# Building the bf16 identity and the two causal masks on GpSimd instead of loading them as inputs

A Trainium2 kernel in raw Bass, reviewed for correctness before it was run.

## The reference

~~~python
import numpy as np
import jax
import jax.numpy as jnp
def _softmax(x, axis=-1):
    return jax.nn.softmax(x, axis=axis)
def _gelu(x):
    return jax.nn.gelu(x, approximate=True)
def _silu(x):
    return jax.nn.silu(x)
def _sigmoid(x):
    return jax.nn.sigmoid(x)
def _layernorm(x, axis=-1, eps=1e-05):
    m = jnp.mean(x, axis=axis, keepdims=True)
    v = jnp.var(x, axis=axis, keepdims=True)
    return (x - m) / jnp.sqrt(v + eps)
def _scatter_add(tgt, idx, src, axis=0):
    return tgt.at[idx].add(src)
def _segment_sum(src, seg, n):
    return jax.ops.segment_sum(src, seg, n)
kernel_name = 'mk_decoder_preln_d1_seqx_r4_3774bc'
def setup_inputs(seed: int=0):
    np.random.seed(seed)
    _w = jnp.asarray
    def _rec_inputs():
        import jax
        import jax.numpy as jnp
        _rk = jax.random.key(seed)
        x = 4.136e-05 + 0.9999 * jax.random.normal(jax.random.fold_in(_rk, 1), (4, 512, 512), jnp.float32)
        _lenS = 512 - jax.random.randint(jax.random.fold_in(_rk, 7), (4,), 0, max(1, 512 // 4) + 1, jnp.int32)
        _lenS2 = 512 - jax.random.randint(jax.random.fold_in(_rk, 8), (4,), 0, max(1, 512 // 4) + 1, jnp.int32)
        _ctx_1024P = jax.random.normal(jax.random.fold_in(_rk, 11), (4, 16, 256), jnp.float32)
        _ctx_1024c = jax.random.dirichlet(jax.random.fold_in(_rk, 511), 0.3 * jnp.ones((16,), jnp.float32), (4, 512))
        _ctx_1024t = jnp.einsum('bsk,bkd->bsd', _ctx_1024c, _ctx_1024P)
        _ctx_1024t = _ctx_1024t * jax.lax.rsqrt(jnp.mean(jnp.square(_ctx_1024t)) + 1e-12) * 0.953939
        ctx_1024 = -0.000292821 + 1.00034 * (_ctx_1024t + 0.3 * jax.random.normal(jax.random.fold_in(_rk, 611), (4, 512, 256), jnp.float32))
        return (x, ctx_1024)
    x, ctx_1024 = _rec_inputs()
    def _L0_attn_setup():
        import jax, jax.numpy as jnp
        import numpy as np
        import math
        D = 512
        NH = 16
        HD = D // NH
        def rotary_apply(x, cos, sin):
            d = x.shape[-1]
            x1, x2 = (x[..., :d // 2], x[..., d // 2:])
            c, s = (cos[..., :d // 2], sin[..., :d // 2])
            return jnp.concatenate([x1 * c - x2 * s, x2 * c + x1 * s], axis=-1)
        key = jax.random.key(seed)
        k1, k2, k3 = jax.random.split(key, 3)
        x = jax.random.normal(k1, (2, 512, D), dtype=jnp.float32)
        w_qkv = jax.random.normal(k2, (D, 3 * D), dtype=jnp.float32) * (1.0 / math.sqrt(D))
        w_o = jax.random.normal(k3, (D, D), dtype=jnp.float32) * (1.0 / math.sqrt(D))
        return {'x': x, 'w_qkv': w_qkv, 'w_o': w_o}
    _L0_attn_all = _L0_attn_setup()
    _L0_attn_in = {k: v for k, v in _L0_attn_all.items() if k in ('w_qkv', 'w_o')}
    del _L0_attn_all
    def _L0_xattn_setup():
        import jax, jax.numpy as jnp
        import numpy as np
        import math
        B, L, DM = (2, 512, 256)
        DS, DC, EXP = (16, 4, 2)
        DI = EXP * DM
        DR = math.ceil(DM / 16)
        DT_MIN, DT_MAX, DT_FLOOR = (0.001, 0.1, 0.0001)
        def _ssm_forward(hidden_states, z, in_proj_w, conv_w, conv_b, x_proj_w, dt_proj_w, dt_proj_b, A_log, D):
            b = hidden_states.shape[0]
            x = jnp.einsum('ed,bld->bel', in_proj_w, hidden_states)
            xp = jnp.pad(x, ((0, 0), (0, 0), (DC - 1, 0)))
            xc = jax.lax.conv_general_dilated(xp, conv_w[:, None, :], window_strides=(1,), padding='VALID', dimension_numbers=('NCH', 'OIH', 'NCH'), feature_group_count=DI)
            u = jax.nn.silu(xc + conv_b[None, :, None])
            x_dbl = jnp.einsum('ke,bel->bkl', x_proj_w, u)
            dt_lo = x_dbl[:, :DR]
            Bm = x_dbl[:, DR:DR + DS]
            Cm = x_dbl[:, DR + DS:]
            delta = jax.nn.softplus(jnp.einsum('er,brl->bel', dt_proj_w, dt_lo) + dt_proj_b[None, :, None])
            A = -jnp.exp(A_log)
            def step(state, xs):
                d_t, B_t, C_t, u_t = xs
                dA = jnp.exp(d_t[..., None] * A)
                state = state * dA + (d_t * u_t)[..., None] * B_t[:, None, :]
                y_t = jnp.einsum('ben,bn->be', state, C_t)
                return (state, y_t)
            xs = (jnp.moveaxis(delta, -1, 0), jnp.moveaxis(Bm, -1, 0), jnp.moveaxis(Cm, -1, 0), jnp.moveaxis(u, -1, 0))
            state0 = jnp.zeros((b, DI, DS), delta.dtype)
            _, ys = jax.lax.scan(step, state0, xs)
            y = jnp.moveaxis(ys, 0, -1)
            y = y + D[None, :, None] * u
            y = y * jax.nn.silu(z)
            return jnp.swapaxes(y, 1, 2)
        key = jax.random.key(seed)
        ks = jax.random.split(key, 8)
        hidden_states = jax.random.normal(ks[0], (B, L, DM), jnp.float32)
        z = jax.random.normal(ks[1], (B, DI, L), jnp.float32)
        in_proj_w = jax.random.normal(ks[2], (DI, DM), jnp.float32) * DM ** (-0.5)
        conv_w = jax.random.normal(ks[3], (DI, DC), jnp.float32) * DC ** (-0.5)
        conv_b = jnp.zeros((DI,), jnp.float32)
        x_proj_w = jax.random.normal(ks[4], (DR + 2 * DS, DI), jnp.float32) * DI ** (-0.5)
        dt_std = DR ** (-0.5)
        dt_proj_w = jax.random.uniform(ks[5], (DI, DR), jnp.float32, -dt_std, dt_std)
        dt = jnp.exp(jax.random.uniform(ks[6], (DI,), jnp.float32) * (math.log(DT_MAX) - math.log(DT_MIN)) + math.log(DT_MIN))
        dt = jnp.clip(dt, DT_FLOOR)
        dt_proj_b = dt + jnp.log(-jnp.expm1(-dt))
        A_log = jnp.log(jnp.broadcast_to(jnp.arange(1, DS + 1, dtype=jnp.float32), (DI, DS)))
        D = jnp.ones((DI,), jnp.float32)
        return dict(hidden_states=hidden_states, z=z, in_proj_w=in_proj_w, conv_w=conv_w, conv_b=conv_b, x_proj_w=x_proj_w, dt_proj_w=dt_proj_w, dt_proj_b=dt_proj_b, A_log=A_log, D=D)
    _L0_xattn_all = _L0_xattn_setup()
    _L0_xattn_in = {k: v for k, v in _L0_xattn_all.items() if k in ('in_proj_w', 'conv_w', 'conv_b', 'x_proj_w', 'dt_proj_w', 'dt_proj_b', 'A_log', 'D')}
    del _L0_xattn_all
    def _L0_ffn_setup():
        import jax, jax.numpy as jnp
        import numpy as np
        EPS = 1e-06
        Q_B = 128.0
        def layer_norm(x):
            mean = jnp.mean(x, axis=-1, keepdims=True)
            var = jnp.var(x, axis=-1, keepdims=True)
            return (x - mean) / jnp.sqrt(var + EPS)
        def absmax_quant(x):
            gamma = jnp.max(jnp.abs(x), axis=-1, keepdims=True)
            x_hat = jnp.clip(x * Q_B / gamma, -Q_B + EPS, Q_B - EPS)
            return x_hat * gamma / Q_B
        def ternarize_weights(w):
            gamma = jnp.mean(jnp.abs(w))
            return jnp.sign(jnp.round(w / (gamma + EPS))) * gamma
        def bitlinear(x, w):
            xn = layer_norm(x)
            x_hat = xn + jax.lax.stop_gradient(absmax_quant(xn) - xn)
            w_hat = w + jax.lax.stop_gradient(ternarize_weights(w) - w)
            return jnp.einsum('bsd,od->bso', x_hat, w_hat)
        key = jax.random.key(seed)
        k1, k2, k3 = jax.random.split(key, 3)
        B, S, D = (4, 512, 512)
        x = jax.random.normal(k1, (B, S, D), dtype=jnp.float32)
        w_fc = jax.random.normal(k2, (4 * D, D), dtype=jnp.float32) / np.sqrt(D)
        w_proj = jax.random.normal(k3, (D, 4 * D), dtype=jnp.float32) / np.sqrt(4 * D)
        return {'x': x, 'w_fc': w_fc, 'w_proj': w_proj}
    _L0_ffn_all = _L0_ffn_setup()
    _L0_ffn_in = {k: v for k, v in _L0_ffn_all.items() if k in ('w_fc', 'w_proj')}
    del _L0_ffn_all
    return {'x': x, 'ctx_1024': ctx_1024, 'L0_attn_w_qkv': _L0_attn_in['w_qkv'], 'L0_attn_w_o': _L0_attn_in['w_o'], 'L0_xattn_in_proj_w': _L0_xattn_in['in_proj_w'], 'L0_xattn_conv_w': _L0_xattn_in['conv_w'], 'L0_xattn_conv_b': _L0_xattn_in['conv_b'], 'L0_xattn_x_proj_w': _L0_xattn_in['x_proj_w'], 'L0_xattn_dt_proj_w': _L0_xattn_in['dt_proj_w'], 'L0_xattn_dt_proj_b': _L0_xattn_in['dt_proj_b'], 'L0_xattn_A_log': _L0_xattn_in['A_log'], 'L0_xattn_D': _L0_xattn_in['D'], 'L0_ffn_w_fc': _L0_ffn_in['w_fc'], 'L0_ffn_w_proj': _L0_ffn_in['w_proj']}
def reference(x, ctx_1024, L0_attn_w_qkv, L0_attn_w_o, L0_xattn_in_proj_w, L0_xattn_conv_w, L0_xattn_conv_b, L0_xattn_x_proj_w, L0_xattn_dt_proj_w, L0_xattn_dt_proj_b, L0_xattn_A_log, L0_xattn_D, L0_ffn_w_fc, L0_ffn_w_proj):
    import jax
    import jax.numpy as jnp
    def _L0_attn_ref(x, w_qkv, w_o):
        import jax, jax.numpy as jnp
        import numpy as np
        import math
        D = 512
        NH = 16
        HD = D // NH
        def rotary_apply(x, cos, sin):
            d = x.shape[-1]
            x1, x2 = (x[..., :d // 2], x[..., d // 2:])
            c, s = (cos[..., :d // 2], sin[..., :d // 2])
            return jnp.concatenate([x1 * c - x2 * s, x2 * c + x1 * s], axis=-1)
        B, T, _ = x.shape
        qkv = (x @ w_qkv).reshape(B, T, 3, NH, HD)
        q, k, v = (qkv[:, :, 0], qkv[:, :, 1], qkv[:, :, 2])
        inv_freq = 1.0 / 10000.0 ** (jnp.arange(0, HD, 2, dtype=jnp.float32) / HD)
        t = jnp.arange(T, dtype=jnp.float32)
        freqs = jnp.outer(t, inv_freq)
        emb = jnp.concatenate([freqs, freqs], axis=-1)
        cos = jnp.cos(emb)[None, None]
        sin = jnp.sin(emb)[None, None]
        q = rotary_apply(jnp.transpose(q, (0, 2, 1, 3)), cos, sin)
        k = rotary_apply(jnp.transpose(k, (0, 2, 1, 3)), cos, sin)
        v = jnp.transpose(v, (0, 2, 1, 3))
        scores = jnp.einsum('bhqd,bhkd->bhqk', q, k) / math.sqrt(HD)
        causal = jnp.tril(jnp.ones((T, T), dtype=bool))
        scores = jnp.where(causal, scores, -jnp.inf)
        attn = jax.nn.softmax(scores, axis=-1)
        out = jnp.einsum('bhqk,bhkd->bhqd', attn, v)
        out = jnp.transpose(out, (0, 2, 1, 3)).reshape(B, T, D)
        return out @ w_o
    def _L0_xattn_ref(hidden_states, z, in_proj_w, conv_w, conv_b, x_proj_w, dt_proj_w, dt_proj_b, A_log, D):
        import jax, jax.numpy as jnp
        import numpy as np
        import math
        B, L, DM = (2, 512, 256)
        DS, DC, EXP = (16, 4, 2)
        DI = EXP * DM
        DR = math.ceil(DM / 16)
        DT_MIN, DT_MAX, DT_FLOOR = (0.001, 0.1, 0.0001)
        def _ssm_forward(hidden_states, z, in_proj_w, conv_w, conv_b, x_proj_w, dt_proj_w, dt_proj_b, A_log, D):
            b = hidden_states.shape[0]
            x = jnp.einsum('ed,bld->bel', in_proj_w, hidden_states)
            xp = jnp.pad(x, ((0, 0), (0, 0), (DC - 1, 0)))
            xc = jax.lax.conv_general_dilated(xp, conv_w[:, None, :], window_strides=(1,), padding='VALID', dimension_numbers=('NCH', 'OIH', 'NCH'), feature_group_count=DI)
            u = jax.nn.silu(xc + conv_b[None, :, None])
            x_dbl = jnp.einsum('ke,bel->bkl', x_proj_w, u)
            dt_lo = x_dbl[:, :DR]
            Bm = x_dbl[:, DR:DR + DS]
            Cm = x_dbl[:, DR + DS:]
            delta = jax.nn.softplus(jnp.einsum('er,brl->bel', dt_proj_w, dt_lo) + dt_proj_b[None, :, None])
            A = -jnp.exp(A_log)
            def step(state, xs):
                d_t, B_t, C_t, u_t = xs
                dA = jnp.exp(d_t[..., None] * A)
                state = state * dA + (d_t * u_t)[..., None] * B_t[:, None, :]
                y_t = jnp.einsum('ben,bn->be', state, C_t)
                return (state, y_t)
            xs = (jnp.moveaxis(delta, -1, 0), jnp.moveaxis(Bm, -1, 0), jnp.moveaxis(Cm, -1, 0), jnp.moveaxis(u, -1, 0))
            state0 = jnp.zeros((b, DI, DS), delta.dtype)
            _, ys = jax.lax.scan(step, state0, xs)
            y = jnp.moveaxis(ys, 0, -1)
            y = y + D[None, :, None] * u
            y = y * jax.nn.silu(z)
            return jnp.swapaxes(y, 1, 2)
        return _ssm_forward(hidden_states, z, in_proj_w, conv_w, conv_b, x_proj_w, dt_proj_w, dt_proj_b, A_log, D)
    def _L0_ffn_ref(x, w_fc, w_proj):
        import jax, jax.numpy as jnp
        import numpy as np
        EPS = 1e-06
        Q_B = 128.0
        def layer_norm(x):
            mean = jnp.mean(x, axis=-1, keepdims=True)
            var = jnp.var(x, axis=-1, keepdims=True)
            return (x - mean) / jnp.sqrt(var + EPS)
        def absmax_quant(x):
            gamma = jnp.max(jnp.abs(x), axis=-1, keepdims=True)
            x_hat = jnp.clip(x * Q_B / gamma, -Q_B + EPS, Q_B - EPS)
            return x_hat * gamma / Q_B
        def ternarize_weights(w):
            gamma = jnp.mean(jnp.abs(w))
            return jnp.sign(jnp.round(w / (gamma + EPS))) * gamma
        def bitlinear(x, w):
            xn = layer_norm(x)
            x_hat = xn + jax.lax.stop_gradient(absmax_quant(xn) - xn)
            w_hat = w + jax.lax.stop_gradient(ternarize_weights(w) - w)
            return jnp.einsum('bsd,od->bso', x_hat, w_hat)
        h = bitlinear(x, w_fc)
        h = jax.nn.gelu(h, approximate=False)
        return bitlinear(h, w_proj)
    x = x + _L0_attn_ref(_layernorm(x, axis=-1), L0_attn_w_qkv, L0_attn_w_o)
    x = x + _L0_xattn_ref(ctx_1024, _layernorm(x, axis=-1), L0_xattn_in_proj_w, L0_xattn_conv_w, L0_xattn_conv_b, L0_xattn_x_proj_w, L0_xattn_dt_proj_w, L0_xattn_dt_proj_b, L0_xattn_A_log, L0_xattn_D)
    x = x + _L0_ffn_ref(_layernorm(x, axis=-1), L0_ffn_w_fc, L0_ffn_w_proj)
    return x
_drawn_inputs = setup_inputs
def setup_inputs(seed=0):
    import zlib
    import numpy as np
    out = dict(_drawn_inputs(seed))
    spreads = {'L0_xattn_conv_b': (0.0, 0.1), 'L0_xattn_D': (1.0, 0.2)}
    factors = {'L0_xattn_dt_proj_w': 5.392}
    for name, (base, spread) in spreads.items():
        noise = np.random.default_rng([zlib.crc32(name.encode()), seed]).standard_normal(out[name].shape)
        drawn = base * np.exp(spread * noise) if base else spread * noise
        out[name] = jnp.asarray(drawn.astype(out[name].dtype))
    for name, factor in factors.items():
        out[name] = (out[name] * factor).astype(out[name].dtype)
    return out
~~~

## The kernel before

This version passed the check below.

Parts that the change does not touch are left out, as marked.

~~~python
from contextlib import ExitStack
import concourse.bass as bass
from concourse import mybir
F32 = mybir.dt.float32
F32R = mybir.dt.float32r
BF16 = mybir.dt.bfloat16
ALU = mybir.AluOpType
ACT = mybir.ActivationFunctionType
AX = mybir.AxisListType
P = 128
B, L, DM = 4, 512, 512
NH, HD = 16, 32
HALF = HD // 2
DC, DS, DR, TAPS = 256, 16, 16, 4
FF = 4 * DM
LT = L // P
ET = DM // P
KD = DM // P
KC = DC // P
FT = FF // P
SCALE = float(HD) ** -0.5
EPS = 1e-5
EPS_Q = 1e-6
Q_B = 128.0
SLOTS = B * 8
SUBS = 4
CH = 256
XF = 5
P_AT = [0, 512, 1024, 896]
P_W = 1280
def schedule():
    chunk = [0]
    def used():
        chunk[0] += 1
        return chunk[0] - 1
    def release(c):
        return ("wload", c + 2)
    def qk(b, n):
        c = used()
        yield ("rot", b, n, c)
        yield release(c)
    out = [("wload", 0), ("wload", 1), ("xload", 0, 0), ("xload", 0, 1), ("cload", 0)]
    for t in (0, 1):
        out += [("ln1a", 0, t)]
    for et in range(ET):
        out += [("inproj", 0, et)]
    out += [("ln1b", 0, 0), ("ln1b", 0, 1), ("xload", 0, 2), ("xload", 0, 3), ("xproj", 0)]
    out += [("bcload", 0, 0, k) for k in range(SUBS)]
    out += [("ln1a", 0, 2), ("ln1a", 0, 3), ("ln1b", 0, 2), ("ln1b", 0, 3)]
    out += [("dt", 0, 0), ("delta", 0, 0)]
    for n in range(4):
        out += list(qk(0, n))
        out += [("lo", 0, n)]
        if n == 1:
            out += [("stack", 0)]
    out += [("dt", 0, 1), ("delta", 0, 1), ("dt", 0, 2), ("delta", 0, 2)]
    c = used()
    out += [("v", 0, 0, 0, c), ("v", 0, 0, 1, c), release(c)]
    out += [("exp", 0), ("dbu", 0)]
# ... lines 60 to 158 left out
SCHEDULE = schedule()
# ... lines 160 to 169 left out
CHUNK = chunk_contents()
# ... lines 171 to 182 left out
TASK, FREED = bank_tasks()
SCRATCH = {x[:3]: n for n, x in enumerate(x for x in SCHEDULE if x[0] in ("rot", "dt"))}
def scratch_after(item):
    return SCRATCH[item] + 1
def layer_kernel(nc, t_in, out):
    sems = {}
    with ExitStack() as ctx:
        base = [(nc.sbuf_base + 31) // 32 * 32]
        def sb(name, shape, dt=F32):
            size = 4 if dt in (F32, F32R) else 2
            n = size
            for d in shape[1:]:
                n *= d
            at = base[0]
            base[0] += (n + 31) // 32 * 32
            assert base[0] <= nc.sbuf_usable_end, (name, base[0], nc.sbuf_usable_end)
            return nc.alloc_sbuf_tensor_at(name, shape, dt, offset=at)
        def sem(name):
            sems[name] = ctx.enter_context(nc.semaphore(name))
            return sems[name]
        ident = sb("ident", [P, P])
        ones = sb("ones", [P, P])
        neg_half = sb("neg_half", [P, 4])
        phase_base = base[0]
        ident_b = sb("ident_b", [P, P], BF16)
        mask_qk = sb("mask_qk", [P, P], BF16)
        mask_kq = sb("mask_kq", [P, P], BF16)
        pick = sb("pick", [2, 2, P], F32R)
        pick_f = sb("pick_f", [2, 2, P])
        cos = sb("cos", [P, L])
        sin = sb("sin", [P, L])
        in_w = sb("in_w", [P, KC, DM])
        xp_w = sb("xp_w", [P, ET, DR + 2 * DS])
        dt_w = sb("dt_w", [DR, DM])
        small = sb("small", [P, ET, TAPS + 3 + DS])
        conv_w = small[:, :, 0:TAPS]
        conv_b = small[:, :, TAPS:TAPS + 1]
        dt_b = small[:, :, TAPS + 1:TAPS + 2]
        d_skip = small[:, :, TAPS + 2:TAPS + 3]
        a_log = small[:, :, TAPS + 3:]
        a_neg = sb("a_neg", [P, ET, DS])
        x_in = sb("x_in", [P, 2, DM])
# ... lines 225 to 255 left out
        gate = sb("gate", [P, L])
        base[0] = phase_base
        stage = sb("stage", [P, 2, KD * FF])
        low = sb("low", [P, 2, FF], BF16)
# ... lines 260 to 264 left out
        nthr = sb("nthr", [P, 2])
        base[0] -= 0
        act_base = phase_base
        end = base[0]
        base[0] = act_base
        xf = sb("xf", [P, XF, DM])
        xq = sb("xq", [P, 2, DM])
# ... lines 272 to 280 left out
        y_out = sb("y_out", [P, 2, DM])
        assert base[0] <= phase_base + 2 * KD * FF * 4
        ps = ctx.enter_context(nc.psum_tensor("ps", [P, 8, 512], F32))
        M = [ps[:, 0, :], ps[:, 1, :]]
        S_B = ps[:, 2, :]
        T_B = [ps[:, 3, :], ps[:, 4, :]]
        O_B, Z_B = ps[:, 5, :], ps[:, 6, :]
        Y_B = ps[:, 7, :]
        qk_d = nc.dram_tensor("qk_d", [B, 2, NH, 4, HALF, L], F32, kind="Internal").ap()
        bc_d = nc.dram_tensor("bc_d", [B, 2 * DS, L], F32, kind="Internal").ap()
        x2_d = nc.dram_tensor("x2_d", [B, LT, P, DM], F32, kind="Internal").ap()
# ... lines 292 to 300 left out
        x2_stored = sem("x2_stored")
        pool_set = sem("pool_set")
        a_exp = sem("a_exp")
        a_ready = sem("a_ready")
# ... lines 305 to 327 left out
        t_full = sem("t_full")
        p_ready = sem("p_ready")
        pv_done = sem("pv_done")
        norm_done = sem("norm_done")
        ln2_var = sem("ln2_var")
        ln2_rstd = sem("ln2_rstd")
        ln2_ready = sem("ln2_ready")
        gate_ready = sem("gate_ready")
        gated = sem("gated")
        act_own = sem("act_own")
        dve_own = sem("dve_own")
        fw_in = [sem("fw_in0"), sem("fw_in1")]
        wsum_ready = sem("wsum_ready")
        wsum_act = sem("wsum_act")
        wtot_full = sem("wtot_full")
        tern_done = sem("tern_done")
        xf_in = [sem(f"xf_in{i}") for i in range(XF)]
        fx_var = sem("fx_var")
        fx_pow = sem("fx_pow")
        xq_done = sem("xq_done")
        tr_full = sem("tr_full")
        tr_hi = sem("tr_hi")
        tr_free = sem("tr_free")
        fc_full = sem("fc_full")
        gelu_done = sem("gelu_done")
        fh_var = sem("fh_var")
        fh_pow = sem("fh_pow")
        fh_nmr = sem("fh_nmr")
        hn_done = sem("hn_done")
        hq_done = sem("hq_done")
        proj_full = sem("proj_full")
        y_ready = sem("y_ready")
        y_stored = [sem("y_stored0"), sem("y_stored1")]
        CONSTS = [
            (ident, t_in["ident"]), (ident_b, t_in["ident_b"]), (mask_qk, t_in["mask_qk"]),
            (mask_kq, t_in["mask_kq"]), (pick_f, t_in["pick"]), (in_w, t_in["in_w"]), (small, t_in["small"]),
            (xp_w, t_in["xp_w"]), (dt_w, t_in["dt_w"]), (cos, t_in["cos"]), (sin, t_in["sin"]),
        ]
        ALL_CONSTS = 16 * len(CONSTS)
        def sub(j):
            return j // 32, j // 16 % 2, j // 4 % 4, j % 4
        def freed(eng, n):
            if n >= 2:
                who, count = FREED[n - 2]
                eng.wait_ge(m_free[who], count)
        def emptied(eng, n):
            who, count = FREED[n]
            eng.wait_ge(m_free[who], count)
        class Own:
            def __init__(self, eng, s):
                self.eng, self.s, self.n = eng, s, 0
            def done(self, ins):
                ins.then_inc(self.s, 1)
                self.n += 1
            def settle(self):
                self.eng.wait_ge(self.s, self.n)
        S_UNITS = [[(0, 3, 0)], [(0, 2, 0), (0, 0, 384)], [(1, 3, 0)], [(1, 2, 0), (1, 0, 384)],
                   [(0, 1, 0), (1, 1, 256)]]
        T_UNITS = [[(0, 0, 0)], [(0, 1, 0), (0, 3, 384)], [(1, 0, 0)], [(1, 1, 0), (1, 3, 384)],
                   [(0, 2, 0), (1, 2, 256)]]
        block = ctx.enter_context(nc.Block())
        @block.sync
        def _(sp):
            for dst, src in CONSTS:
                sp.dma_start(dst[:], src).then_inc(consts_in, 16)
            for kind, *a in SCHEDULE:
                if kind == "wload":
                    c, = a
                    if c >= 2:
                        user = max(TASK[x[:4] if x[0] == "v" else x[:3]] + (x[0] == "rot")
# ... lines 398 to 400 left out
                        sp.wait_ge(m_full, user + 1)
                    sp.dma_start(w_ring[:, c % 2], t_in["w_attn"][CHUNK[c]]).then_inc(w_in[c % 2], 16)
                elif kind == "xload":
                    b, t = a
                    i = LT * b + t
                    if i >= 2:
                        sp.wait_ge(m_full, TASK["ln1b", (i - 2) // LT, (i - 2) % LT] + 1)
                    sp.dma_start(x_in[:, i % 2], t_in["x"][b, t]).then_inc(x_in_s[i % 2], 16)
                elif kind == "cload":
                    b, = a
                    if b:
                        sp.wait_ge(m_full, TASK["inproj", b - 1, ET - 1] + 1)
                    sp.dma_start(ctx_in[:], t_in["ctx"][b]).then_inc(ctx_in_s, 16)
                elif kind == "lo":
                    b, n = a
# ... lines 416 to 423 left out
                elif kind == "bcload":
# ... lines 425 to 427 left out
                    if n:
                        sp.wait_ge(ch_done, 16 * (n - 1) + 12 + k + 1)
                    for tile, row in ((b_bc, 0), (c_bc, DS)):
                        r = row + 8 * half + 2 * k
                        src = bc_d[b, r:r + 2, :].rearrange("a n -> (a n)").partition_broadcast(P)
                        sp.dma_start(tile[:, 2 * k:2 * k + 2, :].rearrange("p a n -> p (a n)"), src)\
# ... lines 434 to 447 left out
                elif kind == "resid":
                    b, = a
                    if b:
                        sp.wait_ge(x2_stored, 16 * b)
                    sp.dma_start(xr[:], t_in["x"][b].rearrange("t p n -> p t n")).then_inc(resid_in, 16)
                elif kind == "x2store":
                    b, = a
                    emptied(sp, TASK["yt", b, ET - 1])
                    sp.dma_start(x2_d[b].rearrange("t p n -> p t n"), xr[:]).then_inc(x2_stored, 16)
            sp.wait_ge(x2_stored, 16 * B)
            sp.wait_ge(y_done, SUBS * SLOTS)
            sp.wait_ge(p_ready, 5 * SLOTS)
            sp.wait_ge(norm_done, SLOTS // 2)
            sp.wait_ge(gated, B * ET)
            for n, w in enumerate(("w_fc", "w_pr")):
                sp.dma_start(stage[:, n, :], t_in[w]).then_inc(fw_in[n], 16)
            sp.wait_ge(tern_done, 16)
            for t in range(B * LT):
                if t >= XF:
                    sp.wait_ge(y_ready, t - XF + 1)
                sp.dma_start(xf[:, t % XF, :], x2_d[t // LT, t % LT]).then_inc(xf_in[t % XF], 16)
                if t >= XF:
                    d = t - XF
                    sp.dma_start(out[d // LT, d % LT], y_out[:, d % 2, :]).then_inc(y_stored[d % 2], 16)
            for t in range(B * LT - XF, B * LT):
                sp.wait_ge(y_ready, t + 1)
                sp.dma_start(out[t // LT, t % LT], y_out[:, t % 2, :]).then_inc(y_stored[t % 2], 16)
            for n in range(2):
                sp.wait_ge(y_stored[n], 16 * B * LT // 2)
        @block.gpsimd
        def _(pool):
            for ap, value in ((ones[:], 1.0), (neg_half[:], -0.5), (x_pad[:, 0:TAPS - 1], 0.0),
                              (da[:, :, :, 0:1], 0.0)):
                nc.gpsimd.memset(ap, value).then_inc(pool_set, 1)
            pool.wait_ge(pool_set, 4)
            for kind, *a in SCHEDULE:
                if kind == "dbu":
                    j, = a
                    b, half, et, k = sub(j)
                    pool.wait_ge(du_ready, ET * b + et + 1)
                    pool.wait_ge(bc_in[k], 32 * (2 * b + half + 1))
                    if j >= 3:
                        pool.wait_ge(y_done, j - 2)
                    nc.gpsimd.tensor_tensor(hb[:, j % 3], du[:, et, :].unsqueeze(1).to_broadcast([P, 2, L]),
                                            b_bc[:, 2 * k:2 * k + 2, :], ALU.mult).then_inc(dbu_ready, 1)
                elif kind == "ln1a":
                    b, t = a
                    i = LT * b + t
                    pool.wait_ge(ln1_var, i + 1)
                    nc.gpsimd.tensor_tensor(rstd[:, i % 2], mv[:, i % 2, 1:2], neg_half[:, 0:1], ALU.pow)\
                        .then_inc(ln1_rstd, 1)
                elif kind == "ln2a":
                    b, = a
                    pool.wait_ge(ln2_var, b + 1)
                    nc.gpsimd.tensor_tensor(rstd2[:], ve2[:], neg_half[:], ALU.pow).then_inc(ln2_rstd, 1)
            for t in range(B * LT):
                for n in range(2):
                    pool.wait_ge(fx_var, 2 * t + n + 1)
                    nc.gpsimd.tensor_tensor(fx[:, t % 2, 2 + n:3 + n], fx[:, t % 2, 4 + n:5 + n],
                                            neg_half[:, 0:1], ALU.pow).then_inc(fx_pow, 1)
                if t >= 1:
                    pool.wait_ge(fh_var, t)
                    nc.gpsimd.tensor_tensor(fh[:, (t - 1) % 2, 2:3], fh[:, (t - 1) % 2, 4:5],
                                            neg_half[:, 0:1], ALU.pow).then_inc(fh_pow, 1)
            t = B * LT - 1
            pool.wait_ge(fh_var, t + 1)
            nc.gpsimd.tensor_tensor(fh[:, t % 2, 2:3], fh[:, t % 2, 4:5], neg_half[:, 0:1], ALU.pow)\
                .then_inc(fh_pow, 1)
        @block.scalar
        def _(act):
            own = Own(act, act_own)
            act.wait_ge(consts_in, ALL_CONSTS)
            nc.scalar.activation(a_neg[:], a_log, ACT.Exp).then_inc(a_exp, 1)
            nc.scalar.activation(pick[:], pick_f[:], ACT.Copy).then_inc(pick_ready, 1)
            act.wait_ge(pool_set, 4)
            for kind, *a in SCHEDULE:
                if kind == "exp":
                    j, = a
                    b, half, et, k = sub(j)
                    act.wait_ge(a_ready, 1)
                    act.wait_ge(delta_ready, ET * b + et + 1)
                    if j >= 2:
                        act.wait_ge(scan_done, j - 1)
                    for m in range(2):
                        n = 8 * half + 2 * k + m
                        ins = nc.scalar.activation(da[:, j % 2, m, 1:L], delta[:, et, 1:L], ACT.Exp,
                                                   scale=a_neg[:, et, n:n + 1])
                    ins.then_inc(da_ready, 1)
                elif kind == "ln1b":
                    b, t = a
                    n = TASK[kind, b, t]
                    act.wait_ge(m_full, n + 1)
                    if b and t == 0:
                        act.wait_ge(m_full, TASK["v", b - 1, 1, 1] + 1)
                    nc.scalar.activation(xn_t[:, :, P * t:P * t + P], M[n % 2].rearrange("p (d k) -> p d k", d=KD),
                                         ACT.Copy).then_inc(m_free["act"], 1)
                elif kind == "inproj":
                    b, et = a
                    n = TASK[kind, b, et]
                    i = ET * b + et
                    act.wait_ge(m_full, n + 1)
                    if i:
                        act.wait_ge(conv_done, 3 * i)
                    if b:
                        act.wait_ge(yacc_done, 8 * (b - 1) + et + 1)
                        act.wait_ge(du_ready, ET * (b - 1) + et + 1)
                    nc.scalar.activation(u[:, et, :], M[n % 2], ACT.Identity, bias=conv_b[:, et, :],
                                         scale=conv_w[:, et, TAPS - 1:TAPS])
                    nc.scalar.activation(x_pad[:, TAPS - 1:TAPS - 1 + L], M[n % 2], ACT.Copy)\
# ... lines 557 to 624 left out
                                 accum_out=w_sum[:, 1:2]).then_inc(wsum_act, 1)
            act.wait_ge(tern_done, 16)
            tr = 0
            def high(dst):
                nonlocal tr
                act.wait_ge(tr_full, tr + 1)
                nc.scalar.activation(dst, ps[:, 4 + tr % 2, :].rearrange("p (k n) -> p k n", n=P), ACT.Copy)\
                    .then_inc(tr_hi, 1)
                tr += 1
            def hidden(t):
                for n in range(4):
                    act.wait_ge(fc_full, 4 * t + n + 1)
                    if t >= 2:
                        act.wait_ge(tr_full, tr_count(t - 2))
                    nc.scalar.activation(h_sb[:, t % 2, 512 * n:512 * n + 512], ps[:, n, :], ACT.Gelu,
                                         scale=gam[:, 0:1]).then_inc(gelu_done, 1)
                act.wait_ge(fh_nmr, t + 1)
                nc.scalar.activation(h_sb[:, t % 2, :], h_sb[:, t % 2, :], ACT.Identity,
                                     bias=fh[:, t % 2, 3:4], scale=fh[:, t % 2, 2:3]).then_inc(hn_done, 1)
            for step, t in ffn_steps():
                if step == "xt":
                    if t >= 2:
                        act.wait_ge(fc_full, 4 * (t - 1))
                    high(xq_hi[:, t % 2])
                elif step == "fc":
                    hidden(t)
                elif step == "ht":
                    if t:
                        act.wait_ge(proj_full, t)
                    for n in range(4):
                        high(hq_hi[:, 4 * n:4 * n + 4])
        @block.tensor
        def _(pe):
            pe.wait_ge(consts_in, ALL_CONSTS)
            pe.wait_ge(pool_set, 4)
            def chunk_in(c):
                pe.wait_ge(w_in[c % 2], 16 * (c // 2 + 1))
            for kind, *a in SCHEDULE:
                if kind == "ln1b":
                    b, t = a
                    n, i = TASK[kind, b, t], LT * b + t
                    pe.wait_ge(ln1_done, i + 1)
                    freed(pe, n)
                    for d in range(KD):
                        mm = nc.tensor.transpose(M[n % 2][:, P * d:P * d + P], x_in[:, i % 2, P * d:P * d + P],
                                                 ident[:])
                    mm.then_inc(m_full, 1)
                elif kind == "inproj":
                    b, et = a
                    n = TASK[kind, b, et]
                    pe.wait_ge(ctx_in_s, 16 * (b + 1))
                    freed(pe, n)
                    for d in range(KC):
                        mm = nc.tensor.matmul(M[n % 2], in_w[:, d, P * et:P * et + P], ctx_in[:, d, :],
                                              start=(d == 0), stop=(d == KC - 1))
                    mm.then_inc(m_full, 1)
                elif kind == "xproj":
                    b, = a
                    n = TASK[kind, b]
                    pe.wait_ge(u_ready, ET * (b + 1))
                    freed(pe, n)
                    for et in range(ET):
                        mm = nc.tensor.matmul(M[n % 2][0:DR + 2 * DS, :], xp_w[:, et, :], u[:, et, :],
                                              start=(et == 0), stop=(et == ET - 1))
                    mm.then_inc(m_full, 1)
                elif kind == "dt":
                    b, et = a
                    n = TASK[kind, b, et]
                    emptied(pe, TASK["xproj", b])
# ... lines 694 to 719 left out
                elif kind == "s":
# ... lines 721 to 724 left out
                    elif p:
                        pe.wait_ge(m_row_ready, p)
                    for h, i, col in S_UNITS[n]:
                        w = P * (i + 1)
                        nc.tensor.matmul(S_B[:, col:col + w], q_st[:, p % 2, h, P * i:P * i + P],
                                         k_st[:, p % 2, h, 0:w], start=True, stop=False)
                        mm = nc.tensor.matmul(S_B[:, col + w - P:col + w], ident_b[:], mask_qk[:],
                                              start=False, stop=True)
                    mm.then_inc(s_full, 1)
                elif kind == "mt":
                    p, = a
                    pe.wait_ge(max_done, 5 * p + 5)
                    for i in range(LT):
                        mm = nc.tensor.transpose(S_B[0:2, P * i:P * i + P], m_col[:, i, :], ident[:])
                    mm.then_inc(s_full, 1)
                elif kind == "t":
# ... lines 741 to 746 left out
                    bank = T_B[v % 2]
                    for h, jt, col in T_UNITS[n]:
                        w = L - P * jt
                        nc.tensor.matmul(bank[:, col:col + w], k_st[:, p % 2, h, P * jt:P * jt + P],
                                         q_st[:, p % 2, h, P * jt:L], start=True, stop=False)
                        nc.tensor.matmul(bank[:, col:col + P], ident_b[:], mask_kq[:], start=False, stop=False)
                        mm = nc.tensor.matmul(bank[:, col:col + w], pick[:, h, :], m_row[:, P * jt:L],
                                              start=False, stop=True)
                    mm.then_inc(t_full, 1)
# ... lines 756 to 771 left out
                elif kind == "y":
# ... lines 773 to 776 left out
                    for m in range(2):
                        mm = nc.tensor.matmul(Y_B, ident[:], hb[:, j % 3, m, :], start=(j % 4 == 0 and m == 0),
                                              stop=(j % 4 == 3 and m == 1))
                    mm.then_inc(y_done, 1)
# ... lines 781 to 792 left out
                elif kind == "yt":
# ... lines 794 to 797 left out
                    for lt in range(LT):
                        mm = nc.tensor.transpose(M[n % 2][:, P * lt:P * lt + P],
                                                 y_acc[:, b % 2, et, P * lt:P * lt + P], ident[:])
                    mm.then_inc(m_full, 1)
            pe.wait_ge(wsum_ready, 1)
# ... lines 803 to 805 left out
            def turn(src, n):
# ... lines 807 to 809 left out
                for d in range(4):
                    mm = nc.tensor.transpose(ps[:, 4 + tr % 2, P * d:P * d + P], src[:, P * (4 * n + d):P * (4 * n + d + 1)],
                                             ident[:])
                mm.then_inc(tr_full, 1)
                tr += 1
            for step, t in ffn_steps():
                if step == "xt":
                    pe.wait_ge(xq_done, t + 1)
                    turn(xq[:, t % 2, :], 0)
                elif step == "fc":
                    pe.wait_ge(tr_free, tr_x(t))
                    for n in range(4):
                        if t:
                            pe.wait_ge(gelu_done, 4 * (t - 1) + n + 1)
                        for d in range(KD):
                            for m, part in enumerate((xq_hi, xq_lo)):
                                mm = nc.tensor.matmul(ps[:, n, :], part[:, t % 2, d, :], t_fc[:, d, 512 * n:512 * n + 512],
                                                      start=(d == 0 and m == 0), stop=(d == KD - 1 and m == 1))
                        mm.then_inc(fc_full, 1)
                elif step == "ht":
                    pe.wait_ge(hq_done, t + 1)
                    for n in range(4):
                        turn(h_sb[:, t % 2, :], n)
                elif step == "proj":
                    if t:
                        pe.wait_ge(y_ready, t)
                    pe.wait_ge(tr_free, tr_count(t))
                    for k in range(FT):
                        for m, part in enumerate((hq_hi, hq_lo)):
                            mm = nc.tensor.matmul(ps[:, 6, :], part[:, k, :], t_pr[:, k, :],
                                                  start=(k == 0 and m == 0), stop=(k == FT - 1 and m == 1))
                    mm.then_inc(proj_full, 1)
        @block.vector
        def _(dve):
            own = Own(dve, dve_own)
            v = nc.vector
            dve.wait_ge(consts_in, ALL_CONSTS)
            dve.wait_ge(pool_set, 4)
            dve.wait_ge(a_exp, 1)
            v.tensor_scalar(a_neg[:], a_neg[:], -1.0, None, ALU.mult).then_inc(a_ready, 1)
            for kind, *a in SCHEDULE:
                if kind == "scan":
                    j, = a
                    dve.wait_ge(da_ready, j + 1)
                    dve.wait_ge(dbu_ready, j + 1)
                    h = hb[:, j % 3].rearrange("p a n -> p (a n)")
                    v.tensor_tensor_scan(h, da[:, j % 2].rearrange("p a n -> p (a n)"), h, 0.0, ALU.mult, ALU.add)\
                        .then_inc(scan_done, 1)
                elif kind == "ch":
                    j, = a
                    k = j % 4
                    dve.wait_ge(scan_done, j + 1)
                    v.tensor_tensor(hb[:, j % 3], hb[:, j % 3], c_bc[:, 2 * k:2 * k + 2, :], ALU.mult)\
                        .then_inc(ch_done, 1)
                elif kind == "yacc":
                    n, = a
                    b, half, et = n // 8, n // 4 % 2, n % 4
                    dve.wait_ge(y_done, 4 * n + 4)
                    y = y_acc[:, b % 2, et, :]
                    if half == 0:
                        if b >= 2:
                            dve.wait_ge(m_full, TASK["yt", b - 2, et] + 1)
                        ins = v.scalar_tensor_tensor(out=y, in0=u[:, et, :], scalar=d_skip[:, et, :], in1=Y_B,
                                                     op0=ALU.mult, op1=ALU.add)
                    else:
                        dve.wait_ge(yacc_done, n - 3)
                        ins = v.tensor_tensor(y, y, Y_B, ALU.add)
                    ins.then_inc(yacc_done, 1)
                elif kind == "ln1a":
                    b, t = a
                    i = LT * b + t
                    dve.wait_ge(x_in_s[i % 2], 16 * (i // 2 + 1))
# ... lines 882 to 885 left out
                    own.settle()
                    v.tensor_scalar(mv[:, i % 2, 1:2], mv[:, i % 2, 1:2], EPS, None, ALU.add).then_inc(ln1_var, 1)
                elif kind == "ln1b":
                    b, t = a
# ... lines 890 to 903 left out
                elif kind == "delta":
# ... lines 905 to 921 left out
                    v.tensor_tensor(du[:, et, :], d, u[:, et, :], ALU.mult).then_inc(du_ready, 1)
                    v.tensor_scalar(tmp[:, 0, 0:1], d[:, 0:1], 1.0, None, ALU.mult).then_inc(delta_ready, 1)
                    dve.wait_ge(delta_ready, i + 1)
                    v.tensor_copy(tmp[:, 1, 0:1], tmp[:, 0, 0:1]).then_inc(scratch_free, 1)
# ... lines 926 to 947 left out
                elif kind == "s":
# ... lines 949 to 953 left out
                    else:
                        for h, i, col in S_UNITS[n]:
                            ins = v.tensor_reduce(m_col[:, i, h:h + 1], S_B[:, col:col + P * (i + 1)], AX.X, ALU.max,
                                                  negate=True)
                        ins.then_inc(max_done, 1)
# ... lines 959 to 974 left out
                elif kind == "ln2a":
# ... lines 976 to 982 left out
                    own.settle()
                    v.tensor_scalar(ve2[:], mv2[:, :, 1], EPS, None, ALU.add).then_inc(ln2_var, 1)
                elif kind == "ln2b":
                    b, = a
# ... lines 987 to 1005 left out
            dve.wait_ge(wtot_full, 1)
            own.done(v.tensor_scalar(gam[:], ps[:, 0, 0:2], 1.0 / (DM * FF), None, ALU.mult))
            own.settle()
            own.done(v.tensor_scalar(thr[:], gam[:], EPS_Q, 0.5, ALU.add, ALU.mult))
# ... lines 1010 to 1012 left out
            for n in range(8):
# ... lines 1014 to 1016 left out
                if n >= 2:
                    dve.wait_ge(tern_done, 2 * n - 2)
                v.tensor_scalar(low[:, n % 2, :], src, nthr[:, w:w + 1], None, ALU.is_lt).then_inc(tern_done, 1)
                dve.wait_ge(tern_done, 2 * n + 1)
                v.scalar_tensor_tensor(out=dst, in0=src, scalar=thr[:, w:w + 1], in1=low[:, n % 2, :],
# ... lines 1022 to 1030 left out
            def quantize(x, f, sig):
                own.done(v.tensor_reduce(f[:, 8:9], x, AX.X, ALU.max, apply_absolute_value=True))
                own.settle()
                own.done(v.reciprocal(f[:, 9:10], f[:, 8:9]))
                own.done(v.tensor_scalar(f[:, 11:12], f[:, 8:9], 1.0 / Q_B, None, ALU.mult))
                own.settle()
                own.done(v.tensor_scalar(f[:, 10:11], f[:, 9:10], Q_B, None, ALU.mult))
                own.settle()
                own.done(v.tensor_scalar(x, x, f[:, 10:11], Q_B, ALU.mult, ALU.min))
                own.settle()
                v.tensor_scalar(x, x, -Q_B, f[:, 11:12], ALU.max, ALU.mult).then_inc(sig, 1)
            def x_norm(t):
# ... lines 1043 to 1048 left out
                own.settle()
                v.tensor_scalar(f[:, 4:5], f[:, 1:2], EPS, None, ALU.add).then_inc(fx_var, 1)
                dve.wait_ge(fx_pow, 2 * t + 1)
                own.done(v.tensor_scalar(f[:, 6:7], f[:, 1:2], f[:, 2:3], f[:, 2:3], ALU.mult, ALU.mult))
                own.settle()
                v.tensor_scalar(f[:, 5:6], f[:, 6:7], EPS_Q, None, ALU.add).then_inc(fx_var, 1)
                dve.wait_ge(fx_pow, 2 * t + 2)
                own.done(v.tensor_scalar(f[:, 7:8], f[:, 2:3], f[:, 3:4], None, ALU.mult))
                own.settle()
                if t >= 2:
# ... lines 1059 to 1062 left out
            x_norm(0)
            for step, t in ffn_steps():
                if step == "xt":
                    if t >= 2:
                        dve.wait_ge(fc_full, 4 * (t - 1))
                    low_part(xq_lo[:, t % 2], xq_hi[:, t % 2])
                    if t + 1 < B * LT:
                        x_norm(t + 1)
                elif step == "fc":
                    f = fh[:, t % 2]
                    for n in range(4):
# ... lines 1074 to 1077 left out
                    own.settle()
                    v.tensor_scalar(f[:, 4:5], f[:, 1:2], EPS_Q, None, ALU.add).then_inc(fh_var, 1)
                    dve.wait_ge(fh_pow, t + 1)
                    v.tensor_scalar(f[:, 3:4], f[:, 0:1], f[:, 2:3], -1.0, ALU.mult, ALU.mult).then_inc(fh_nmr, 1)
                    dve.wait_ge(hn_done, t + 1)
                    quantize(h_sb[:, t % 2, :], f, hq_done)
                elif step == "ht":
                    if t:
                        dve.wait_ge(proj_full, t)
                    for n in range(4):
                        low_part(hq_lo[:, 4 * n:4 * n + 4], hq_hi[:, 4 * n:4 * n + 4])
                elif step == "proj":
                    dve.wait_ge(proj_full, t + 1)
                    if t >= 2:
                        dve.wait_ge(y_stored[t % 2], 16 * (t // 2))
                    v.scalar_tensor_tensor(out=y_out[:, t % 2, :], in0=ps[:, 6, :], scalar=gam[:, 1:2],
                                           in1=xf[:, t % XF, :], op0=ALU.mult, op1=ALU.add).then_inc(y_ready, 1)
def ffn_steps():
    n = B * LT
    yield ("xt", 0)
    for t in range(n + 1):
        if t < n:
            yield ("fc", t)
            if t + 1 < n:
                yield ("xt", t + 1)
        if t:
            yield ("ht", t - 1)
            yield ("proj", t - 1)
def tr_order():
    n, at = 0, {}
    for step, t in ffn_steps():
        if step in ("xt", "ht"):
            n += 1 if step == "xt" else 4
            at[step, t] = n
    return at
TR = tr_order()
def tr_x(t):
    return TR["xt", t]
tr_xfull = tr_x
def tr_count(t):
    return TR["ht", t]
def constants():
    import numpy as np
    pos = np.arange(L, dtype=np.float32)
    inv = (1.0 / np.float32(10000.0) ** (np.arange(0, HD, 2, dtype=np.float32) / np.float32(HD))).astype(np.float32)
    angle = np.tile((inv[:, None] * pos[None, :]).astype(np.float32), (P // HALF, 1))
    row, col = np.arange(P)[:, None], np.arange(P)[None, :]
    pick = np.zeros((2, 2, P), np.float32)
    pick[0, 0] = pick[1, 1] = 1.0
    import ml_dtypes
    bf = ml_dtypes.bfloat16
    return {
        "cos": np.cos(angle).astype(np.float32), "sin": np.sin(angle).astype(np.float32),
        "ident": np.eye(P, dtype=np.float32), "ident_b": np.eye(P).astype(bf),
        "mask_qk": np.where(col > row, -1e30, 0.0).astype(bf), "mask_kq": np.where(row > col, -1e30, 0.0).astype(bf),
        "pick": pick,
    }
def kernel(**inputs):
    import numpy as np
    import concourse.bacc as bacc
    from concourse.bass_utils import run_bass_kernel_spmd
    a = {k: np.ascontiguousarray(v) for k, v in inputs.items()}
    def rows(w):
        return w.reshape(w.shape[0] // P, P, w.shape[1]).transpose(1, 0, 2)
    w = a["L0_attn_w_qkv"].reshape(DM, 3, NH, 2, HALF)
    chunks = []
    for half in range(2):
        for which in range(2):
            part = w[:, which, 8 * half:8 * half + 8]
            chunks.append(rows(part.transpose(0, 2, 1, 3).reshape(DM, CH)))
    wv = a["L0_attn_w_qkv"][:, 2 * DM:]
    for m in (wv, a["L0_attn_w_o"]):
        for c in range(2):
            chunks.append(rows(m[:, CH * c:CH * c + CH]))
    def cols(m):
        return m.reshape(ET, P, -1).transpose(1, 0, 2)
    arrays = {
        "x": a["x"].reshape(B, LT, P, DM),
        "ctx": a["ctx_1024"].transpose(0, 2, 1).reshape(B, KC, P, L).transpose(0, 2, 1, 3),
        "w_attn": np.stack(chunks),
        "in_w": rows(a["L0_xattn_in_proj_w"].T),
        "xp_w": rows(a["L0_xattn_x_proj_w"].T),
        "dt_w": a["L0_xattn_dt_proj_w"].T,
        "small": np.concatenate([cols(a["L0_xattn_conv_w"]), cols(a["L0_xattn_conv_b"]),
                                 cols(a["L0_xattn_dt_proj_b"]), cols(a["L0_xattn_D"]),
                                 cols(a["L0_xattn_A_log"])], axis=2),
        "w_fc": rows(a["L0_ffn_w_fc"].T).reshape(P, KD * FF),
        "w_pr": rows(a["L0_ffn_w_proj"].T).reshape(P, FT * DM),
        **constants(),
    }
    arrays = {f"in_{k}": np.ascontiguousarray(v) for k, v in arrays.items()}
    nc = bacc.Bacc("TRN2", target_bir_lowering=False, num_devices=1)
    t_in = {k[3:]: nc.dram_tensor(k, v.shape, mybir.dt.from_np(v.dtype), kind="ExternalInput").ap()
            for k, v in arrays.items()}
    out = nc.dram_tensor("out_y", (B, LT, P, DM), F32, kind="ExternalOutput").ap()
    layer_kernel(nc, t_in, out)
    r = run_bass_kernel_spmd(nc, [arrays], core_ids=[0])
    return r.results[0]["out_y"].reshape(B, L, DM)
~~~

## The change

The attention score matmuls need a bf16 identity and two triangular bf16 masks, which the host used to prepare and SP used to load. The change drops those three inputs and lets GpSimd build them at kernel start: a zero memset of each tile, then one affine select that fills the diagonal with 1 or the forbidden triangle with `MASKED`. The startup counts on `pool_set` rise to match, so ScalarE, TensorE and VectorE start their schedule loops only once the tiles are complete.

~~~diff
--- before.py
+++ after.py
@@ -21,8 +21,9 @@
 SCALE = float(HD) ** -0.5
 EPS = 1e-5
 EPS_Q = 1e-6
 Q_B = 128.0
+MASKED = -1e30
 SLOTS = B * 8
 SUBS = 4
 CH = 256
 XF = 5
@@ -358,10 +359,9 @@
         proj_full = sem("proj_full")
         y_ready = sem("y_ready")
         y_stored = [sem("y_stored0"), sem("y_stored1")]
         CONSTS = [
-            (ident, t_in["ident"]), (ident_b, t_in["ident_b"]), (mask_qk, t_in["mask_qk"]),
-            (mask_kq, t_in["mask_kq"]), (pick_f, t_in["pick"]), (in_w, t_in["in_w"]), (small, t_in["small"]),
+            (ident, t_in["ident"]), (pick_f, t_in["pick"]), (in_w, t_in["in_w"]), (small, t_in["small"]),
             (xp_w, t_in["xp_w"]), (dt_w, t_in["dt_w"]), (cos, t_in["cos"]), (sin, t_in["sin"]),
         ]
         ALL_CONSTS = 16 * len(CONSTS)
         def sub(j):
@@ -478,9 +478,15 @@
         def _(pool):
             for ap, value in ((ones[:], 1.0), (neg_half[:], -0.5), (x_pad[:, 0:TAPS - 1], 0.0),
                               (da[:, :, :, 0:1], 0.0)):
                 nc.gpsimd.memset(ap, value).then_inc(pool_set, 1)
-            pool.wait_ge(pool_set, 4)
+            for ap in (ident_b, mask_qk, mask_kq):
+                nc.gpsimd.memset(ap[:], 0.0).then_inc(pool_set, 1)
+            pool.wait_ge(pool_set, 7)
+            for ap, keep, fill, step in ((ident_b, ALU.not_equal, 1.0, -1), (mask_qk, ALU.is_ge, MASKED, -1),
+                                         (mask_kq, ALU.is_ge, MASKED, 1)):
+                nc.gpsimd.affine_select(out=ap[:], in_=ap[:], compare_op=keep, fill=fill, base=0,
+                                        pattern=[[step, P]], channel_multiplier=-step).then_inc(pool_set, 1)
             for kind, *a in SCHEDULE:
                 if kind == "dbu":
                     j, = a
                     b, half, et, k = sub(j)
@@ -518,9 +524,9 @@
             own = Own(act, act_own)
             act.wait_ge(consts_in, ALL_CONSTS)
             nc.scalar.activation(a_neg[:], a_log, ACT.Exp).then_inc(a_exp, 1)
             nc.scalar.activation(pick[:], pick_f[:], ACT.Copy).then_inc(pick_ready, 1)
-            act.wait_ge(pool_set, 4)
+            act.wait_ge(pool_set, 10)
             for kind, *a in SCHEDULE:
                 if kind == "exp":
                     j, = a
                     b, half, et, k = sub(j)
@@ -655,9 +661,9 @@
                         high(hq_hi[:, 4 * n:4 * n + 4])
         @block.tensor
         def _(pe):
             pe.wait_ge(consts_in, ALL_CONSTS)
-            pe.wait_ge(pool_set, 4)
+            pe.wait_ge(pool_set, 10)
             def chunk_in(c):
                 pe.wait_ge(w_in[c % 2], 16 * (c // 2 + 1))
             for kind, *a in SCHEDULE:
                 if kind == "ln1b":
@@ -843,9 +849,9 @@
         def _(dve):
             own = Own(dve, dve_own)
             v = nc.vector
             dve.wait_ge(consts_in, ALL_CONSTS)
-            dve.wait_ge(pool_set, 4)
+            dve.wait_ge(pool_set, 10)
             dve.wait_ge(a_exp, 1)
             v.tensor_scalar(a_neg[:], a_neg[:], -1.0, None, ALU.mult).then_inc(a_ready, 1)
             for kind, *a in SCHEDULE:
                 if kind == "scan":
@@ -1120,18 +1126,13 @@
     import numpy as np
     pos = np.arange(L, dtype=np.float32)
     inv = (1.0 / np.float32(10000.0) ** (np.arange(0, HD, 2, dtype=np.float32) / np.float32(HD))).astype(np.float32)
     angle = np.tile((inv[:, None] * pos[None, :]).astype(np.float32), (P // HALF, 1))
-    row, col = np.arange(P)[:, None], np.arange(P)[None, :]
     pick = np.zeros((2, 2, P), np.float32)
     pick[0, 0] = pick[1, 1] = 1.0
-    import ml_dtypes
-    bf = ml_dtypes.bfloat16
     return {
         "cos": np.cos(angle).astype(np.float32), "sin": np.sin(angle).astype(np.float32),
-        "ident": np.eye(P, dtype=np.float32), "ident_b": np.eye(P).astype(bf),
-        "mask_qk": np.where(col > row, -1e30, 0.0).astype(bf), "mask_kq": np.where(row > col, -1e30, 0.0).astype(bf),
-        "pick": pick,
+        "ident": np.eye(P, dtype=np.float32), "pick": pick,
     }
 def kernel(**inputs):
     import numpy as np
     import concourse.bacc as bacc
~~~

## The check

The check is the build for the chip, then a run in the instruction-level simulator with its race detector on. The run must end, and the outputs must be finite and agree with the reference within bounds. The ways it can end:

A. it passes
B. a data race: two accesses to the same memory (SBUF, PSUM or DRAM) that nothing orders, a PSUM bank conflict among them
C. a semaphore race: a wait that different increments can meet, or an increment or clear that is not ordered with a wait and can change what the wait sees
D. deadlock or hang: instructions wait on each other for ever, whether the build finds the cycle, the simulator stops, or the run times out
E. NaN or inf turns up in an output or on the way
F. wrong values: finite, but they differ from the reference by more than the check allows
G. a read of memory that was never written or still holds another tile's data, or an access out of bounds
H. the build refuses the kernel: no space, an operand or instruction that the hardware rules do not allow, or a check of the builder such as low-precision accumulation
I. the chip stops the program with an error

## The review, before the run

**Order inside GpSimd.** The select reads and rewrites a tile that a memset has just zeroed. The Trainium skill's GPSIMD Engine Reference says that consecutive Pool instructions are no barrier between Q7 cores, so a wait is the safe form. It is there: four old memsets plus three new ones give 7, and `pool.wait_ge(pool_set, 7)` stands before the first select. The three selects touch three different tiles and need no order among themselves. GpSimd never reads those tiles again. Its later operand `neg_half` is covered by the wait at 7.

**Counts on `pool_set`.** Increments are 4 + 3 + 3 = 10, all from GpSimd, once each and outside any loop. At 7 every increment issued so far is required, and the last three are issued only after that wait. At 10 every increment that will ever come is required. No subset of increments can satisfy either wait. The old waits at 4 in ScalarE, TensorE and VectorE are all now 10. GpSimd waits on nothing but itself before these increments, so no cycle arises.

**Counts on `consts_in`.** The list falls from 11 entries to 8. `ALL_CONSTS` is computed from `len(CONSTS)`, so it becomes 128 and the waits follow. Each entry still adds 16. Nothing visible waits on a partial count.

**Readers.** In the visible code only TensorE reads `ident_b`, `mask_qk` and `mask_kq`, in the "s" and "t" items. Its `pe.wait_ge(pool_set, 10)` stands before the schedule loop, so every read follows the selects.

**Reuse of the bytes.** All three tiles lie above `phase_base`, under the later `stage`. SP writes `stage` only after `y_done`, `p_ready` and others reach their final counts. TensorE increments `y_done` after its wait at 10, which orders GpSimd's writes before that DMA. The mask reads are ordered through `s_full` and `t_full` into the softmax, and `sp.wait_ge(p_ready, 5 * SLOTS)` closes them. The writer changed from DMA to GpSimd, but the chain still covers it.

**Mask geometry.** This place deserves the least trust, since a flipped sign would still run. The affine value is `base + channel_multiplier * p + step * i`; the input is kept where the comparison with zero holds, and `fill` is written elsewhere.
- `ident_b`: step -1, multiplier 1, value p - i. `not_equal` keeps 0 off the diagonal and writes 1.0 at p = i.
- `mask_qk`: value p - i. `is_ge` keeps 0 for col <= row and fills col > row. For p = 3, i = 4 the value is -1, so it is filled. The old host line was `col > row`.
- `mask_kq`: step 1, multiplier -1, value i - p. It fills row > col. For p = 4, i = 3 the value is -1, so it is filled. The old line was `row > col`.

The diagonal stays unmasked in both masks, since 0 >= 0 keeps the input.

**Pattern and shape.** `[[step, P]]` covers 128 columns and each tile is `[P, P]`, so every element is written by the memset and then by the select. Nothing is left uninitialised.

**Numerics.** `MASKED` is the same -1e30, finite in bf16. The zeros and ones are exact. The product of `ident_b` and a mask contributes 0 or about -1e30 as before, with no infinity and no new NaN.

**Build.** All operands are bf16 in SBUF, 2-byte elements at 32-byte aligned offsets, and input and output have one dtype. No PSUM operand is involved, which GpSimd could not access. The tiles keep their allocation, so SBUF use is unchanged. The host dictionary and `CONSTS` drop the same three keys, so no `t_in` lookup is left dangling in the visible code. `row`, `col` and `ml_dtypes` have no other use inside `constants()`.

**What remains.** The residual risks are a builder rule on the select's bf16 operands or comparison, and a use of the removed inputs in omitted lines. The diff leaves those lines untouched.

A 93%, B 1%, C 1%, D 1%, E 0.5%, F 1.5%, G 0.5%, H 1%, I 0.5%.

Forecast: A

## The result

The version passed the check.

## Which parts matter

Each of these was run through the same check:

- the change without its part at lines 482 to 482 (from `pool.wait_ge(pool_set, 4)`) of the kernel before: deadlocked ("DeadlockException: Deadlock detected! / simulate(): machine quiescent with 9 timeline(s) still parked — deadlock: /   core 0 I-134: parked on SemWait { wait: SyncWait { sync_type: semaphore, id: 120, ant_name: Some("m_full"), wait_mode: sem_ge_imm, wait_value: Some(5), wait_reg: None }, receive_overhead_ns: 0 }")
- the change without its part at lines 522 to 522 (from `act.wait_ge(pool_set, 4)`) of the kernel before: passed the check
- the change without its part at lines 659 to 659 (from `pe.wait_ge(pool_set, 4)`) of the kernel before: passed the check

## Why

**The counts.** `pool_set` now gets 4 memset increments, 3 more from the added memsets and 3 from the selects, 10 in all, once each. The waits in ScalarE, TensorE and VectorE ask for exactly 10. One run decides that these belong together: with GpSimd's part left out and the rest kept, it deadlocked.

In that run GpSimd raises `pool_set` to 4 and nothing raises it further. TensorE's `pe.wait_ge(pool_set, 10)` stands ahead of its schedule loop, and the visible `m_full` increments all lie inside that loop, behind it.

The printed message shows a waiter on `m_full` at 5 and does not name its engine. SP fits. In the schedule, four "inproj" items and the first "ln1b" come before `("xload", 0, 2)`. That item has i = 2 and waits for `TASK["ln1b", (i - 2) // LT, (i - 2) % LT] + 1`. If tasks are numbered in schedule order, this is 4 + 1 = 5. So SP would wait for TensorE, and TensorE for increments that no instruction makes. The numbering function is in left-out lines, and the other parked timelines are not printed.

**Memset before select.** Each select reads and rewrites its own tile. `pool.wait_ge(pool_set, 7)` needs all seven memsets, and the three later increments are issued only behind it. Keeping 4 there would have left the mask memsets without a semaphore order against the selects. Raising it to 10 would have made GpSimd wait for its own later instructions. Neither was run.

**Selects before the mask matmuls.** TensorE's wait at 10 is sufficient. It is not the only order, because putting it back to 4 also passed. The visible code offers another path: ScalarE still waited at 10 in that run, its "ln1b" copy increments `m_free["act"]`, and TensorE's `freed(pe, n)` waits on `m_free` before it reuses a bank. VectorE, also still at 10, is likely a second path through `ln1_done`, whose increment is in left-out lines.

ScalarE's own wait at 10 was likewise not needed alone: back at 4, the run passed, and no visible ScalarE line reads the three tiles. Both waits back at 4 together, and VectorE's wait back at 4, were not run.

**Geometry.** `mask_qk` has value p - i, keeps values at or above 0 and fills col > row. `mask_kq` has value i - p and fills row > col. `ident_b` fills where p - i is 0. These equal the deleted host expressions.

A flipped sign in `mask_kq` would, in each diagonal block, have let later keys into the score banks and shut earlier ones out; this was not run. A flip in `mask_qk` may be milder. That mask feeds the row maximum in `m_col`, which in the visible code reaches the other scores only as a shift per query through `pick` and `m_row`, and a softmax that is then normalised is insensitive to such a shift while the exponentials stay in range. So the pass probably tests `mask_kq` more sharply than `mask_qk`, whose correctness rests mainly on the index arithmetic.

**Consts.** `ALL_CONSTS` follows `len(CONSTS)`, so dropping three loads lowers the waits from 176 to 128 together with the increments.

**Not settled.** No run shows whether the wait at 7 is needed, or which chain covers TensorE when its own wait is at 4.

## On a chip

A simulator pass leaves open how the chip runs an affine select on bf16 tiles with a fill of -1e30; nothing shown covers that. The order of memset and select rests on the code's `pool.wait_ge(pool_set, 7)`, the form that the Trainium skill's GPSIMD Engine Reference asks for where one Pool instruction reads what another core wrote in the one before.

## The review in hindsight

The forecast was right. The deciding steps were the count, "4 + 3 + 3 = 10, all from GpSimd, once each and outside any loop", and the sign check of each select against the deleted host line. The run without GpSimd's part confirms that the count of 10 depends on that block.

One step was right and can be added to: "Its `pe.wait_ge(pool_set, 10)` stands before the schedule loop, so every read follows the selects." The run with this wait at 4 also passed, so in that run some other order covered the reads; `freed(pe, n)` and ScalarE's `m_free["act"]` increment are visible candidates.

The review was also right to call the wait the safe form. The rule it cited concerns partitions written by a different core, and here memset and select cover the same partitions, so that page shows neither that the wait is strictly necessary nor that it can be dropped.

## What to carry to other kernels

When a constant moves from a load to on-chip construction, recount its semaphore in producer and consumers together: raising the consumers' waits without the producer's increments deadlocked here. A startup wait that can be lowered without failing shows that in that run another chain covered it or that nothing behind it needed the order, not that all such waits can be lowered at once. Compare each generated mask with the host formula on the diagonal and on one element either side of it.
